# A change to a kernel

A Trainium2 kernel in raw Bass. Each change is traced through the code before it is run; then its result is given, and at the end why.

## The inputs

From the reference program:

~~~python
kernel_name = 'mk_gnn_resnorm_d4_gnn_r32_0ad430'
~~~

The reference program's inputs, by name, type and shape:

~~~text
x: float32 [3125, 128]
src: int32 [53125]
dst: int32 [53125]
edge_attr_20: float32 [53125, 20]
edge_attr_64: float32 [53125, 64]
edge_weight: float32 [53125]
L0_gnn_eps: float32 [4]
L0_gnn_W1: float32 [4, 32, 128]
L0_gnn_b1: float32 [4, 32]
L0_gnn_g1: float32 [4, 32]
L0_gnn_bt1: float32 [4, 32]
L0_gnn_W2: float32 [4, 32, 32]
L0_gnn_b2: float32 [4, 32]
L0_gnn_g2: float32 [4, 32]
L0_gnn_bt2: float32 [4, 32]
L0_gnn_W3: float32 [4, 128, 32]
L0_gnn_b3: float32 [4, 128]
L1_gnn_W1: float32 [128, 320]
L1_gnn_b1: float32 [128]
L1_gnn_W2: float32 [128, 128]
L1_gnn_b2: float32 [128]
L1_gnn_U1: float32 [128, 256]
L1_gnn_c1: float32 [128]
L1_gnn_U2: float32 [128, 128]
L1_gnn_c2: float32 [128]
L2_gnn_W1: float32 [3, 128, 256]
L2_gnn_W2: float32 [3, 256, 128]
L2_gnn_gamma: float32 [3, 256]
L2_gnn_beta: float32 [3, 256]
L2_gnn_t: float32 [3]
L3_gnn_W_in: float32 [128, 128]
L3_gnn_b_in: float32 [128]
L3_gnn_W_f: float32 [128, 20]
L3_gnn_b_f: float32 [128]
L3_gnn_W_out: float32 [128, 128]
L3_gnn_b_out: float32 [128]
~~~

## The kernel

This version passes the check below. Parts that the changes do not touch are left out, as marked.

~~~python
import numpy as np
import concourse.bass as bass
import concourse.mybir as mybir
from contextlib import ExitStack
F32, BF16, F16 = mybir.dt.float32, mybir.dt.bfloat16, mybir.dt.float16
I32, I16 = mybir.dt.int32, mybir.dt.int16
ALU = mybir.AluOpType
ACT = mybir.ActivationFunctionType
AX = mybir.AxisListType
N = 3125
E = 53125
D = 128
P = 125
NT = N // P
NC = E // P
# ... lines 16 to 18 left out
UH = 3
US = 2 * UH
STEPS = (NC + US - 1) // US
AS = 3
ASTEPS = (NC + AS - 1) // AS
PW = 450
PIECES = [(j, j * PW, min(PW, N - j * PW)) for j in range((N + PW - 1) // PW)]
NP = len(PIECES)
ACT_P = [0, 2, 4]
DVE_P = [1, 3, 5, 6]
GL, GH = 4, 32
# ... lines 30 to 34 left out
EPS_BN = 1e-5
EPS_LN = 1e-5
# ... lines 37 to 44 stand in the diff
    def __call__(self, ins):
        self.n += 1
        ins.then_inc(self.sem, 1)
        self.eng.wait_ge(self.sem, self.base + self.n)
        if self.apart:
            self.eng.nop(nofuse=True)
class Words:
    def __init__(self, region, at=0, end=None):
        self.region, self.at, self.end = region, at, end or region.shape[1]
    def __call__(self, rows, cols, dt=F32):
        words = cols if dt in (F32, I32) else (cols + 1) // 2
        ap = self.region[:, self.at:self.at + words]
        self.at += words
        assert self.at <= self.end, (self.at, self.end)
        return (ap if dt == F32 else ap.bitcast(dt))[0:rows, 0:cols]
def build(nc, a, out):
    ctx = ExitStack()
    with ctx, nc.allow_non_contiguous_dma(reason="small columns"):
# ... lines 63 to 67 left out
        def phase(body, *args, **options):
            body(G, *args, **options)
# ... lines 70 to 72 left out
        adj_all = ctx.enter_context(nc.sbuf_tensor("adj", [P, NT * N + 1], F16))
        adj = adj_all[:, 0:NT * N].rearrange("p (s n) -> p s n", n=N)
        work = ctx.enter_context(nc.sbuf_tensor("work", [128, 4 * N], F32))
        small = ctx.enter_context(nc.sbuf_tensor("small", [128, 1256], F32))
        ranges = ctx.enter_context(nc.sbuf_tensor("ranges", [1, NR * NT], I32))
        ident = ctx.enter_context(nc.sbuf_tensor("ident", [128, 128], F32))
        ps = ctx.enter_context(nc.psum_tensor("ps", [128, 8, 512], F32))
        T = [work[:, k * N:(k + 1) * N] for k in range(4)]
        p_rows = nc.dram_tensor("p_rows", (N, D), F32, kind="Internal").ap()
        h_rows = nc.dram_tensor("h_rows", (N, D), F32, kind="Internal").ap()
        edge_rows = nc.dram_tensor("edge_rows", (E, ROW), F32, kind="Internal").ap()
        deg_row = nc.dram_tensor("deg_row", (1, N), F32, kind="Internal").ap()
        x_kept = nc.dram_tensor("x_kept", (D, N), F32, kind="Internal").ap()
# ... lines 86 to 95 left out
        phase(genconv)
        phase(layernorm)
# ... lines 98 to 106 stand in the diff
    nc, a, sem, work, ranges, ident, ps = (G[k] for k in ("nc", "a", "sem", "work", "ranges", "ident", "ps"))
    src_f, dst_f, pos_f, meta = (keep[k] for k in ("src_f", "dst_f", "pos_f", "meta"))
    w_ = Words(work, 0, 6400)
    raw_s, raw_d, raw_r = w_(P, NC, I32), w_(P, NC, I32), w_(P, NC)
    rows_i, rows_f = w_(CR, CJ * P, I32), w_(CR, CJ * P)
# ... lines 112 to 119 stand in the diff
        (NC + 1, F32), (NC + 1, F32), (NC, F32), (NC, BF16)))
    before, rest = w_(P, P, BF16), w_(P, P, BF16)
# ... lines 122 to 125 left out
    with nc.Block() as block:
# ... lines 127 to 133 left out
        def _(eng):
            imprecise = dict(allow_small_or_imprecise_dtypes=True)
            step = Steps(eng, s_p)
            eng.iota(tile_lo, pattern=[[P, NT]], base=0, channel_multiplier=0, **imprecise).then_inc(s_const, 1)
            eng.iota(chunk_id, pattern=[[1, CJ]], base=1, channel_multiplier=CJ, **imprecise).then_inc(s_const, 1)
            eng.iota(bin_id, pattern=[[1, NB]], base=0, channel_multiplier=0, **imprecise).then_inc(s_const, 1)
            eng.memset(ident[:, :], 0.0)
            eng.memset(rest, 1.0).then_inc(s_const, 1)
            step(eng.memset(before, 1.0))
            eng.affine_select(out=ident[:, :], in_=ident[:, :], compare_op=ALU.not_equal, fill=1.0, base=0,
                              pattern=[[-1, 128]], channel_multiplier=1).then_inc(s_const, 1)
            eng.affine_select(out=before, in_=before, compare_op=ALU.is_gt, fill=0.0, base=0,
# ... lines 146 to 149 left out
            eng.partition_all_reduce(keym, keys, CR, bass.bass_isa.ReduceOp.max).then_inc(s_keym, 1)
            with eng.Fori(0, NB // 2) as i:
                for k in range(2):
# ... lines 153 to 156 left out
                    eng.tensor_tensor(pos_f, pos_f, chosen[k], ALU.add).then_inc(s_placed, 1)
                    eng.tensor_copy(bins[:, bass.ds(h + 1, 1)], place[k][0:1, NC:NC + 1]).then_inc(s_bin, 1)
        @block.scalar
        def _(eng):
            with eng.Fori(0, NB // 2) as i:
# ... lines 162 to 165 left out
        def _(eng):
# ... lines 167 to 170 left out
            with eng.Fori(0, NB // 2) as i:
                for k in range(2):
                    eng.wait_ge(s_hot, i * 2 + k + 1)
                    eng.matmul(ps[0:P, 2 * k, 0:NC], before, hot[k], start=True, stop=True)
                    eng.matmul(ps[0:P, 2 * k + 1, 1:NC + 1], rest, hot[k], start=True, stop=True).then_inc(s_rank, 1)
        @block.vector
        def _(eng):
            step = Steps(eng, s_v)
            eng.wait_ge(s_load, 64)
            eng.wait_ge(s_const, 6)
            eng.tensor_copy(src_f[:, 0:NC], raw_s)
# ... lines 182 to 189 stand in the diff
                eng.memset(earlier[k][:, NC:NC + 1], 0.0)
                eng.memset(ps[0:P, 2 * k + 1, 0:1], 0.0)
# ... lines 192 to 195 left out
            eng.tensor_scalar(chunk_rev, chunk_id, -1.0, float(NC + 1), ALU.mult, ALU.add)
# ... lines 197 to 205 left out
            step(eng.tensor_tensor(g3, mn3, lo3, ALU.subtract))
            step(eng.tensor_scalar(g3, g3, float(P), None, ALU.is_lt))
            step(eng.tensor_tensor(h3, h3, g3, ALU.mult))
            step(eng.tensor_tensor(g3, h3, rv3, ALU.mult))
            step(eng.tensor_reduce(keys[:, 0:NT], g3, axis=AX.X, op=ALU.max))
            step(eng.tensor_tensor(g3, h3, id3, ALU.mult))
            eng.tensor_reduce(keys[:, NT:2 * NT], g3, axis=AX.X, op=ALU.max).then_inc(s_keys, 1)
            step(eng.tensor_scalar(whole_b, src_f[:, 0:NC], 1.0 / P, None, ALU.mult))
            step(eng.tensor_copy(hi, whole_b))
            step(eng.tensor_scalar(fixb, hi, float(P), None, ALU.mult))
            step(eng.tensor_tensor(fixb, fixb, src_f[:, 0:NC], ALU.is_gt))
            step(eng.tensor_tensor(hi, hi, fixb, ALU.subtract))
            step(eng.tensor_scalar(fixb, hi, float(P), float(P), ALU.mult, ALU.add))
            step(eng.tensor_tensor(fixb, fixb, src_f[:, 0:NC], ALU.is_le))
            step(eng.tensor_tensor(hi, hi, fixb, ALU.add))
            def hots(k, h):
                eng.tensor_scalar(hot[k], hi, bin_id[:, bass.ds(h, 1)], None, ALU.is_equal).then_inc(s_hot, 1)
            def scan(k, h):
# ... lines 224 to 228 left out
                eng.tensor_tensor_scan(place[k], ps[0:P, 2 * k + 1, 0:NC + 1], earlier[k],
                                       place[1 - k][:, NC:NC + 1], ALU.add, ALU.add).then_inc(s_scan, 1)
# ... lines 231 to 233 left out
                eng.scalar_tensor_tensor(chosen[k], hi, bin_id[:, bass.ds(h, 1)], place[k][:, 0:NC], ALU.is_equal,
                                         ALU.mult).then_inc(s_chosen, 1)
# ... lines 236 to 238 left out
            with eng.Fori(1, NB // 2) as i:
                hots(0, i * 2)
                scan(1, nc.s_assert_within(i * 2 - 1, 1, NB - 1))
                hots(1, i * 2 + 1)
                scan(0, i * 2)
            scan(1, NB - 1)
            eng.wait_ge(s_placed, NB + 2)
            eng.wait_ge(s_bin, NB + 2)
            step(eng.tensor_scalar(whole_b, pos_f, 1.0 / P, None, ALU.mult))
            step(eng.tensor_copy(hi, whole_b))
            step(eng.tensor_scalar(fixb, hi, float(P), None, ALU.mult))
            step(eng.tensor_tensor(fixb, fixb, pos_f, ALU.is_gt))
            step(eng.tensor_tensor(hi, hi, fixb, ALU.subtract))
            step(eng.tensor_scalar(fixb, hi, float(P), float(P), ALU.mult, ALU.add))
            step(eng.tensor_tensor(fixb, fixb, pos_f, ALU.is_le))
            step(eng.tensor_tensor(hi, hi, fixb, ALU.add))
            step(eng.tensor_scalar(fixb, hi, -float(P), None, ALU.mult))
            step(eng.tensor_tensor(fixb, pos_f, fixb, ALU.add))
            step(eng.tensor_scalar(fixb, fixb, float(NC), None, ALU.mult))
            step(eng.tensor_tensor(pos_f, fixb, hi, ALU.add))
            def row(k):
                return table[:, k * NT:(k + 1) * NT]
            def ceil_div(out, x, size):
                step(eng.tensor_scalar(whole, x, 1.0 / size, None, ALU.mult))
                step(eng.tensor_copy(out, whole))
                step(eng.tensor_scalar(fix, out, float(size), None, ALU.mult))
                step(eng.tensor_tensor(fix, fix, x, ALU.is_lt))
                step(eng.tensor_tensor(out, out, fix, ALU.add))
# ... lines 267 to 292 stand in the diff
                                                ("nc", "a", "sem", "work", "ranges", "ident", "ps", "adj"))
    small, edge_rows = G["small"], G["edge_rows"]
    src_f, dst_f, pos_f, meta = (keep[k] for k in ("src_f", "dst_f", "pos_f", "meta"))
    w_, far = Words(work, 0, 6400), Words(work, 8960)
    iota16 = w_(P, N, I16)
    src_hot = [w_(P, N, BF16), w_(P, N, BF16), far(P, N, BF16)]
    dst_hot = [far(P, P, BF16) for _ in range(AS)]
    counts = w_(P, N, F16)
# ... lines 301 to 307 left out
    s_hot, s_free = [sem("hots_ready") for _ in range(AS)], [sem("hots_free") for _ in range(AS)]
# ... lines 309 to 316 left out
    with nc.Block() as block:
        @block.sync
        def _(eng):
            def fill(q):
                for b, (k0, k1) in enumerate(SETS):
# ... lines 322 to 331 left out
        def _(eng):
# ... lines 333 to 335 left out
            def scatter(q):
                for b, (k0, k1) in enumerate(SETS):
# ... lines 338 to 342 left out
                    eng.tensor_copy(idx[:, k0:k1], pos_f[:, bass.ds(c, n)]).then_inc(s_meta[b], 1)
# ... lines 344 to 354 left out
        def _(eng):
            def store(w, g):
                n = len(groups[g])
                at = nc.s_assert_within(w * P - P, 0, N - P) if not isinstance(w, int) else w * P - P
                eng.wait_ge(s_tr, (w - 1) * 4 + g + 1)
                eng.activation(adj[:, groups[g][0]:groups[g][-1] + 1, bass.ds(at, P)],
                               MISC[0:P, 0:128 * n].rearrange("p (b q) -> p b q", q=128)[:, :, 0:P],
                               ACT.Copy).then_inc(s_store, 1)
            def tile(w):
                if not first_of_all(w):
                    for g in range(4):
                        store(w, g)
                eng.wait_ge(s_tile, w + 1)
                for j in on_scalar:
                    _, c0, cw = PIECES[j]
                    eng.activation(counts[:, c0:c0 + cw], ps[0:P, j, 0:cw], ACT.Copy).then_inc(s_cs, 1)
            tile(0)
            with eng.Fori(1, NT) as w:
                tile(nc.s_assert_within(w, 1, NT))
# ... lines 374 to 376 left out
        def _(eng):
# ... lines 378 to 380 left out
            def hots(w, c, t, k):
                if not first_of_all(t):
                    eng.wait_ge(s_free[k], t)
                eng.tensor_scalar(dst_hot[k], iota16[:, bass.ds(w * P, P)], dst_f[:, bass.ds(c + k, 1)],
                                  None, ALU.is_equal)
                eng.tensor_scalar(src_hot[k], iota16, src_f[:, bass.ds(c + k, 1)], None,
                                  ALU.is_equal).then_inc(s_hot[k], 1)
# ... lines 388 to 410 stand in the diff
            with eng.Fori(1, NT - 1) as w:
                tile(w)
            tile(NT - 1)
# ... lines 414 to 419 stand in the diff
                    for j, c0, cw in PIECES:
                        if opens is not None and k == 0 and not first_of_all(opens):
                            if j in on_scalar:
                                eng.wait_ge(s_cs, (opens - 1) * len(on_scalar) + on_scalar.index(j) + 1)
                            else:
                                eng.wait_ge(s_cv, (opens - 1) * len(on_vector) + on_vector.index(j) + 1)
                        ins = eng.matmul(ps[0:P, j, 0:cw], dst_hot[k], src_hot[k][:, c0:c0 + cw],
                                         start=opens is not None and k == 0, stop=False, skip_group_check=True)
                    ins.then_inc(s_free[k], 1)
            def transposes(w, g):
                if first_of_all(w):
                    return
                if g:
                    eng.wait_ge(s_store, (w - 1) * 4 + g)
                for b, s in enumerate(groups[g]):
# ... lines 435 to 442 stand in the diff
                with eng.Fori(2, count - 1) as i:
                    step(before + i)
# ... lines 445 to 450 stand in the diff
            with eng.Fori(1, NT) as w:
                tile(nc.s_assert_within(w, 1, NT))
# ... lines 453 to 456 left out
def gin(G):
# ... lines 458 to 466 left out
    stats, mv, sd, scale, shift, tmp = s_(GH, 6 * NP), s_(GH, 2), s_(GH, 1), s_(GH, 1), s_(GH, 1), s_(GH, 1)
# ... lines 468 to 482 left out
    with nc.Block() as block:
# ... lines 484 to 492 left out
        def _(eng):
# ... lines 494 to 504 left out
            first = once.n
            PER = 12
            with eng.Fori(0, GL) as l:
# ... lines 508 to 517 left out
                for b, s0, s1 in halves:
# ... lines 519 to 522 left out
                    eng.tensor_tensor(parts[:, s0:s1, 2 * GH:3 * GH], rest[:, s0:s1, :],
                                      parts[:, s0:s1, GH:2 * GH], ALU.subtract).then_inc(s_parts, 1)
# ... lines 525 to 528 left out
                for n in range(2):
# ... lines 530 to 539 left out
                    eng.tensor_tensor(shift, vl[:, 3 * n + 2:3 * n + 3], tmp, ALU.subtract).then_inc(s_aff[n], 1)
                for j in DVE_P:
                    _, c0, cw = PIECES[j]
                    eng.wait_ge(s_x, l * NP + j + 1)
                    eng.tensor_scalar(X[:, c0:c0 + cw], ps[:, j, 0:cw], b3l, None, ALU.add).then_inc(s_xv, 1)
# ... lines 545 to 589 left out
                def tile(s, start, last):
                    for j, c0, cw in PIECES:
                        if isinstance(s, int):
                            w, m = parts[:, s, 0:YW - 1], adj[:, s, c0:c0 + cw]
                        else:
                            w = parts[:, bass.ds(s, 1), 0:YW - 1].rearrange("p o c -> p (o c)")
                            m = adj[:, bass.ds(s, 1), c0:c0 + cw].rearrange("p o c -> p (o c)")
                        ins = eng.matmul(ps[0:YW - 1, j, 0:cw], w, m, start=start, stop=last, skip_group_check=True)
                        if last:
                            ins.then_inc(s_sum, 1)
# ... lines 600 to 617 left out
def layernorm(G, save_degree=False):
# ... lines 619 to 624 left out
    s_var, s_sd, s_inv, s_deg = (sem(n) for n in ("variance_ready", "deviation_ready", "inverted", "degree_saved"))
    with nc.Block() as block:
# ... lines 627 to 632 left out
        def _(eng):
            eng.memset(epsc, EPS_LN)
            eng.memset(ones, 1.0 / D).then_inc(s_const, 1)
            for j, c0, cw in PIECES:
                eng.tensor_tensor(z[:, c0:c0 + cw], T[0][:, c0:c0 + cw], z[:, c0:c0 + cw], ALU.add).then_inc(s_z, 1)
            if save_degree:
                eng.wait_ge(s_deg, 16)
            for j, c0, cw in PIECES:
                eng.wait_ge(s_mean, j + 1)
                eng.tensor_tensor(d[:, c0:c0 + cw], z[:, c0:c0 + cw], ps[:, j, 0:cw], ALU.subtract).then_inc(s_d, 1)
            for j, c0, cw in PIECES:
                eng.wait_ge(s_sd, j + 1)
                eng.reciprocal(sq[:, c0:c0 + cw], sq[:, c0:c0 + cw]).then_inc(s_inv, 1)
                eng.wait_ge(s_inv, j + 1)
                eng.tensor_tensor(T[0][:, c0:c0 + cw], d[:, c0:c0 + cw], sq[:, c0:c0 + cw], ALU.mult)
# ... lines 648 to 663 left out
                eng.wait_ge(s_var, j + 1)
                eng.activation(sq[:, c0:c0 + cw], ps[:, j, 0:cw], ACT.Sqrt, bias=epsc).then_inc(s_sd, 1)
# ... lines 666 to 683 stand in the diff
    x, R = T[0], T[2]
    gathered = [T[0][0:P, h * UH * D:(h + 1) * UH * D] for h in range(2)]
    HALVES = range(2)
    q_rows = work[0:P, 4 * N - NT * D:4 * N].rearrange("p (s c) -> p s c", c=D)
    r_ = Words(work, N, 2 * N)
    src_i, dst_f = r_(P, NC + 1, I32), r_(P, NC + 1)
    row_ring = r_(P, US * D)
    rows = [row_ring[:, h * UH * D:(h + 1) * UH * D] for h in HALVES]
    stage = [T[2][0:P, g * 512:(g + 1) * 512] for g in range(5)] + [row_ring[:, 0:512], row_ring[:, 512:640]]
    hots = r_(P, US * P)
    hot = [hots[:, h * UH * P:(h + 1) * UH * P] for h in HALVES]
    dst_i = hots[:, 0:NC].bitcast(I32)
# ... lines 696 to 719 left out
    with nc.Block() as block:
        @block.sync
        def _(eng):
# ... lines 723 to 735 left out
            def body(w, c, q, opens):
                for h in HALVES:
                    if not first_of_all(q):
                        eng.wait_ge(s_prod[h], q)
                    eng.dma_start(attr[h], a["edge_attr_64"][:, bass.ds((c + h * UH) * P, UH * P)]).then_inc(s_attr[h], 16)
            walk(nc, eng, ranges, R_DST, body, lambda q: None)
        @block.gpsimd
        def _(eng):
# ... lines 744 to 751 left out
            def body(w, c, q, opens):
                for h in HALVES:
                    if not first_of_all(q):
                        eng.wait_ge(s_add[h], q)
                        eng.nop(nofuse=True)
                    eng.tensor_copy(idx[h], src_i[:, bass.ds(c + h * UH, UH)]).then_inc(s_idx[h], 1)
                    eng.wait_ge(s_idx[h], q + 1)
                    eng.nop(nofuse=True)
                    for k in range(UH):
                        eng.indirect_dma_start(gathered[h][:, k * D:(k + 1) * D], None, p_rows[:, :],
                                               bass.IndirectOffsetOnAxis(ap=idx[h][:, k:k + 1], axis=0)
                                               ).then_inc(s_g[h], 16)
            walk(nc, eng, ranges, R_DST, body, lambda q: None)
        @block.vector
        def _(eng):
            eng.wait_ge(s_load, 80)
            eng.tensor_copy(dst_f[:, 0:NC], dst_i).then_inc(s_dst, 1)
            for g, tiles in groups:
                n = len(tiles)
                eng.wait_ge(s_rows, g + 1)
                eng.tensor_tensor(q_rows[:, tiles[0]:tiles[-1] + 1, :],
                                  ps[0:P, 4 + g % 4, 0:n * D].rearrange("p (s c) -> p s c", c=D),
                                  b1.unsqueeze(1).to_broadcast([P, n, D]), ALU.add).then_inc(s_q, 1)
# ... lines 775 to 786 left out
            def add(n, h):
                eng.wait_ge(s_prod[h], n)
                eng.wait_ge(s_g[h], n * (16 * UH))
                if h == 1 or not isinstance(n, int):
                    eng.wait_ge(s_tot[h], n - 1 + h)
                eng.tensor_tensor(rows[h], PROD[h], gathered[h], ALU.add).then_inc(s_add[h], 1)
            def split(w, q):
# ... lines 794 to 798 left out
                for k in range(2):
                    eng.tensor_copy(q_part[k], rest).then_inc(s_split, 1)
                    eng.wait_ge(s_split, w * 4 + 2 * k + 1)
                    eng.tensor_tensor(rest, rest, q_part[k], ALU.subtract).then_inc(s_split, 1)
# ... lines 803 to 810 left out
            def body(w, c, q, opens):
                for h in HALVES:
                    hots_of(w, c, q, h)
                if not first_of_all(q):
                    add(q, 1)
                if opens:
                    split(w, q)
                for h in HALVES:
                    transposed(q, h)
                add(q + 1, 0)
            walk(nc, eng, ranges, R_DST, body, lambda q: add(q, 1))
        @block.scalar
        def _(eng):
            for g, tiles in groups:
                eng.wait_ge(s_rows, g + 1)
                eng.activation(stage[g], ps[0:P, g % 4, 0:len(tiles) * D], ACT.Copy).then_inc(s_p, 1)
# ... lines 827 to 835 left out
            def evacuate(w):
                eng.wait_ge(s_tile, w)
                at = nc.s_assert_within(w * P - P, 0, N - P) if not isinstance(w, int) else w * P - P
                eng.activation(R[:, bass.ds(at, P)], SUM, ACT.Copy).then_inc(s_ev, 1)
            def body(w, c, q, opens):
                if not first_of_all(q):
                    relu(q, 1)
                widen(q, 0)
                if opens and not first_of_all(q):
                    evacuate(w)
                widen(q, 1)
                relu(q + 1, 0)
# ... lines 848 to 850 left out
        def _(eng):
# ... lines 852 to 887 left out
            def body(w, c, q, opens):
# ... lines 889 to 909 left out
            def end(q):
                total(q, 1)
                boundary(False).then_inc(s_tile, 1)
# ... lines 913 to 919 left out
    with nc.Block() as block:
# ... lines 921 to 943 left out
        def _(eng):
# ... lines 945 to 947 left out
            for j, c0, cw in PIECES:
                eng.wait_ge(s_o, j + 1)
                eng.tensor_scalar(out[:, c0:c0 + cw], ps[:, j, 0:cw], c2, None, ALU.add)
# ... lines 951 to 955 left out
def genconv(G):
# ... lines 957 to 967 left out
    t_all = s_(D, AL)
    ext, lim, spread, top = s_(D, 2), s_(D, 2), s_(D, 1), s_(D, 1)
# ... lines 970 to 976 stand in the diff
    s_tr, s_hi, s_rest, s_mid, s_parts = (sem(n) for n in ("transposed", "high_ready", "rest_ready", "middle_ready",
                                                           "parts_ready"))
    s_used, s_sum, s_dena, s_denv = (sem(n) for n in ("parts_used", "piece_summed", "den_by_scalar", "den_by_vector"))
    s_inv, s_num, s_agg, s_h = sem("den_step"), sem("sums_combined"), sem("aggregate_step"), sem("node_input_ready")
    s_h1, s_h1o, s_var, s_sd, s_aff, s_r1 = (sem(n) for n in ("hidden_product", "hidden_read_out", "variance",
                                                              "deviation", "affine", "hidden_ready"))
    s_x, s_xa, s_xv, s_fin, s_back = (sem(n) for n in ("x_product", "x_by_scalar", "x_by_vector", "weights_free",
                                                       "x_restored"))
# ... lines 985 to 997 stand in the diff
        return table[:, s * P:(s + 1) * P] if isinstance(s, int) else table[:, bass.ds(s * P, P)]
    with nc.Block() as block:
        @block.sync
        def _(eng):
            eng.dma_start(t_all, a["agg_t"].rearrange("(o l) -> o l", o=1).to_broadcast([D, AL])).then_inc(s_t, 16)
            eng.dma_start(x_kept[:, :], T[0]).then_inc(s_saved, 16)
            with eng.Fori(0, AL) as l:
                eng.wait_ge(s_fin, l + 1)
                eng.dma_start(w1, a["agg_w1"][:, bass.ds(l * AH, AH)]).then_inc(s_w1, 16)
                eng.dma_start(vec, a["agg_vec"][:, bass.ds(l * 4, 4)]).then_inc(s_w1, 16)
                eng.wait_ge(s_h, (l + 1) * NP)
                eng.dma_start(w2, a["agg_w2"][:, bass.ds(l * 2, 2), :]).then_inc(s_w2, 16)
# ... lines 1010 to 1013 left out
        def _(eng):
            with eng.Fori(0, AL) as l:
                eng.wait_ge(s_spread, l + 1)
                eng.nop(nofuse=True)
                eng.partition_all_reduce(top, spread, D, bass.bass_isa.ReduceOp.max).then_inc(s_top, 1)
        @block.vector
        def _(eng):
            once = Steps(eng, s_v)
# ... lines 1022 to 1024 left out
            once(eng.memset(tmp, 0.0))
            eng.wait_ge(s_t, 16)
            eng.wait_ge(s_saved, 16)
            first = once.n
            PER = 18
            with eng.Fori(0, AL) as l:
# ... lines 1031 to 1043 left out
                eng.tensor_scalar(spread, spread, 0.0, float(1 << 19), ALU.max, ALU.min).then_inc(s_spread, 1)
# ... lines 1045 to 1051 left out
                eng.tensor_tensor(before_f, before_f, steps_f, ALU.add).then_inc(s_band, 1)
# ... lines 1053 to 1055 left out
                count, before = bands(eng, l)
                with eng.Fori(0, count) as b:
                    r = before + b
                    zs = Steps(eng, s_agg, r * (NP + 3))
                    for c0, c1 in ((0, P), (P, N)):
                        zc, xc = z[:, c0:c1], x[:, c0:c1]
                        zs(eng.tensor_scalar(zc, xc, 0.0, EPS_MSG, ALU.max, ALU.add))
                        eng.tensor_scalar(zc, zc, t_l, shift_s, ALU.mult, ALU.subtract).then_inc(s_z, 1)
                        eng.wait_ge(s_z, r * 4 + (2 if c0 else 0) + 1)
                        eng.tensor_scalar(zc, zc, 0.0, None, ALU.min).then_inc(s_z, 1)
                    def tile(q, s, k):
                        n = r * (2 * NT) + q * NT + s
                        if q == 1:
                            nf = r * NT + s
                            eng.tensor_scalar(m, tile_cols(x, s), 0.0, EPS_MSG, ALU.max, ALU.add).then_inc(s_m, 1)
                            eng.wait_ge(s_m, nf + 1)
                            eng.wait_ge(s_e, n + 1)
                            eng.tensor_tensor(e[k], e[k], m, ALU.mult).then_inc(s_f, 1)
                            eng.wait_ge(s_f, nf + 1)
                        eng.wait_ge(s_hi, n + 1)
                        eng.tensor_tensor(rest, MISC, parts[k][:, 0:D], ALU.subtract).then_inc(s_rest, 1)
                        eng.wait_ge(s_rest, n + 1)
                        eng.tensor_copy(parts[k][:, D:2 * D], rest).then_inc(s_mid, 1)
                        eng.wait_ge(s_mid, n + 1)
                        eng.tensor_tensor(parts[k][:, 2 * D:3 * D], rest, parts[k][:, D:2 * D],
                                          ALU.subtract).then_inc(s_parts, 1)
                        eng.wait_ge(s_parts, n + 2)
# ... lines 1083 to 1089 stand in the diff
                        ds_(eng.scalar_tensor_tensor(d, ac, 0.0, d, ALU.is_equal, ALU.mult))
                    tiles(eng, lambda s, k, first, last: tile(0, s, k))
                    for i, j in enumerate(DVE_P):
                        _, c0, cw = PIECES[j]
                        eng.wait_ge(s_sum, r * (2 * NP) + j + 2)
# ... lines 1095 to 1102 stand in the diff
                        eng.tensor_tensor(d, ps[:, j, 0:cw], d, ALU.mult).then_inc(s_num, 1)
                        eng.wait_ge(s_num, r * NP + j + 2)
                        zs(eng.tensor_tensor(ac, ac, d, ALU.add))
                    zs(eng.tensor_scalar(shift_s, shift_s, -BAND, None, ALU.add))
                    assert zs.n == NP + 3
                for j, c0, cw in PIECES:
                    eng.tensor_tensor(x[:, c0:c0 + cw], x[:, c0:c0 + cw], acc[:, c0:c0 + cw], ALU.add).then_inc(s_h, 1)
                eng.wait_ge(s_w1, l * 32 + 32)
                for k in range(2):
# ... lines 1112 to 1120 left out
                    step(eng.tensor_tensor(sc, sc, vec[:, k:k + 1], ALU.mult))
                    step(eng.tensor_tensor(tmp, mv[:, 0:1], sc, ALU.mult))
                    eng.tensor_tensor(sh, vec[:, 2 + k:3 + k], tmp, ALU.subtract).then_inc(s_aff, 1)
# ... lines 1124 to 1127 left out
                assert step.n == PER, step.n
        @block.scalar
        def _(eng):
            with eng.Fori(0, AL) as l:
                eng.wait_ge(s_band, l + 1)
                eng.nop(nofuse=True)
                count, before = bands(eng, l)
                with eng.Fori(0, count) as b:
                    r = before + b
                    def exponential(q, s, k, first):
                        n = r * (2 * NT) + q * NT + s
                        eng.wait_ge(s_z, r * 4 + (2 if first else 4))
                        eng.wait_ge(s_tr, n + (2 if first else 1))
# ... lines 1141 to 1149 left out
                    for q in range(2):
                        exponential(q, 0, 0, True)
                        exponential(q, 1, 1, False)
                        def body(s, k, first, last):
                            high(q, s, k, first)
                            if not last and not (isinstance(s, int) and s >= 23):
                                exponential(q, s + 2, k, False)
# ... lines 1157 to 1179 left out
        def _(eng):
# ... lines 1181 to 1183 left out
            with eng.Fori(0, AL) as l:
                eng.wait_ge(s_band, l + 1)
                eng.nop(nofuse=True)
                count, before = bands(eng, l)
# ... lines 1188 to 1246 left out
def interaction(G):
    nc, a, sem, work, small, ranges, ident, ps, T, adj = (
        G[k] for k in ("nc", "a", "sem", "work", "small", "ranges", "ident", "ps", "T", "adj"))
    h_rows, edge_rows = G["h_rows"], G["edge_rows"]
    x, S = T[0], T[2]
    S_late = work[:, 2 * N - P:3 * N]
# ... lines 1253 to 1261 left out
    attr, rel = free(P, US * ROW), free(P, US)
# ... lines 1263 to 1275 left out
    s_half, s_tile, s_ev = sem("half_ready"), sem("tile_summed"), sem("tile_read_out")
    A_MAX = 40.0
# ... lines 1278 to 1292 stand in the diff
            for dst, src in ((w_in, a["int_w_in"]), (w_out, a["int_w_out"]),
                             (b_out, a["int_b_out"].rearrange("(c o) -> c o", o=1)),
# ... lines 1295 to 1306 left out
            for g, tiles in groups:
                eng.wait_ge(s_h, g + 1)
                eng.dma_start(h_view[:, tiles[0]:tiles[-1] + 1, :],
                              stage[g][:, 0:len(tiles) * D].rearrange("p (s c) -> p s c", c=D)).then_inc(s_hrow, 16)
            eng.wait_ge(s_hrow, 16 * len(groups))
        @block.gpsimd
        def _(eng):
# ... lines 1314 to 1333 left out
            def body(w, c, q):
                for h in HALVES:
                    eng.wait_ge(s_msg[h], q + 1)
                    eng.nop(nofuse=True)
                    eng.tensor_copy(idx[h], dst_i[:, bass.ds(c + h * UH, UH)]).then_inc(s_idx[h], 1)
                    eng.wait_ge(s_idx[h], q + 1)
                    eng.nop(nofuse=True)
                    for k in range(UH):
                        eng.indirect_dma_start(gathered[h][:, k * D:(k + 1) * D], None, h_rows[:, :],
                                               bass.IndirectOffsetOnAxis(ap=idx[h][:, k:k + 1], axis=0)
                                               ).then_inc(s_g[h], 16)
            units(eng, body)
        @block.vector
        def _(eng):
# ... lines 1348 to 1351 left out
            for g, tiles in groups:
                n = len(tiles)
                eng.wait_ge(s_rows, g + 1)
                eng.tensor_tensor(stage[g][:, 0:n * D].rearrange("p (s c) -> p s c", c=D),
                                  ps[0:P, g % 4, 0:n * D].rearrange("p (s c) -> p s c", c=D),
                                  b_in.unsqueeze(1).to_broadcast([P, n, D]), ALU.add).then_inc(s_h, 1)
# ... lines 1358 to 1361 left out
            def hots(q):
                eng.wait_ge(s_agg, q + 1)
                for k in range(US):
                    ins = eng.tensor_scalar(hot[k // UH][:, k % UH * P:(k % UH + 1) * P], iota, rel[:, k:k + 1],
                                            at3[:, k, RCUT_C:RCUT_C + 1], ALU.is_equal, ALU.mult)
                ins.then_inc(s_hot, 1)
            def message(q, h):
                eng.wait_ge(s_ln[h], q + 1)
                eng.scalar_tensor_tensor(soft[h], pre[h], -LOG2, soft[h], ALU.add, ALU.max).then_inc(s_soft[h], 1)
                eng.wait_ge(s_soft[h], q + 1)
                eng.wait_ge(s_g[h], (q + 1) * (16 * UH))
                eng.tensor_tensor(msg[h], soft[h], gathered[h], ALU.mult).then_inc(s_msg[h], 1)
            def body(w, c, q):
                hots(q)
                eng.wait_ge(s_hot, q + 1)
                for h in HALVES:
                    eng.wait_ge(s_tr[h], q + 1)
                eng.nop(nofuse=True)
                eng.tensor_copy(attr, row3[:, bass.ds(c, US), :].rearrange("p c f -> p (c f)")).then_inc(s_st, 1)
                eng.wait_ge(s_st, q + 1)
                eng.tensor_scalar(rel, at3[:, :, SRC_C], tile_lo[:, bass.ds(w, 1)], None, ALU.subtract).then_inc(s_rel, 1)
                for h in HALVES:
                    eng.wait_ge(s_tr[h], q + 2)
                    eng.tensor_copy(attr_t[h], TRANS[h]).then_inc(s_at[h], 1)
                for h in HALVES:
                    message(q, h)
                for h in HALVES:
                    eng.wait_ge(s_pre[h], q + 2)
                    eng.wait_ge(s_msg[h], q + 1)
                    eng.tensor_scalar(soft[h], pre[h], A_MAX, None, ALU.min).then_inc(s_min[h], 1)
                eng.wait_ge(s_rel, q + 1)
            q = units(eng, body)
            hots(q)
# ... lines 1395 to 1397 left out
        def _(eng):
            eng.wait_ge(s_half, 1)
            def evacuate(w):
                eng.wait_ge(s_tile, w + 1)
                eng.activation(S_late[:, bass.ds(w * P, P)], SUM, ACT.Copy).then_inc(s_ev, 1)
            def body(w, c, q, first=False):
                for h in HALVES:
                    eng.wait_ge(s_prod[h], q + 1)
                    eng.wait_ge(s_soft[h], q + 1)
                    eng.activation(pre[h], PROD[h], ACT.Copy).then_inc(s_pre[h], 1)
# ... lines 1408 to 1418 stand in the diff
        def _(eng):
            eng.wait_ge(s_load, WEIGHTS)
            for g, tiles in groups:
                if g >= 4:
                    eng.wait_ge(s_h, g - 3)
                for i, s in enumerate(tiles):
# ... lines 1425 to 1436 left out
            def front(q):
                eng.wait_ge(s_st, q + 1)
                for h in HALVES:
                    eng.transpose(TRANS[h], attr[:, h * UH * ROW:(h + 1) * UH * ROW], ident[0:P, 0:P]).then_inc(s_tr[h], 1)
                for h in HALVES:
                    eng.wait_ge(s_at[h], q + 1)
                    eng.wait_ge(s_pre[h], q + 1)
                    eng.matmul(PROD[h], attr_t[h], w_f, start=True, stop=True).then_inc(s_prod[h], 1)
            def totals(q):
                eng.wait_ge(s_hot, q + 1)
                for h in HALVES:
                    eng.wait_ge(s_msg[h], q + 1)
                    for k in range(UH):
                        ins = eng.matmul(SUM, msg[h][:, k * D:(k + 1) * D], hot[h][:, k * P:(k + 1) * P],
                                         start=False, stop=False, skip_group_check=True)
                ins.then_inc(s_agg, 1)
            def first(w, c, q):
# ... lines 1454 to 1467 stand in the diff
                                                "bias_ready"))
    b_low, e = s_(D, 1), T[1]
    with nc.Block() as block:
# ... lines 1471 to 1483 left out
        def _(eng):
            eng.tensor_scalar(b_low, b_out, -LOG2, None, ALU.add).then_inc(s_b, 1)
            for j, c0, cw in PIECES:
                eng.wait_ge(s_o, j + 1)
                eng.tensor_scalar(e[:, c0:c0 + cw], ps[:, j, 0:cw], b_out, A_MAX, ALU.add, ALU.min).then_inc(s_m, 1)
            eng.wait_ge(s_b, 1)
            for j, c0, cw in PIECES:
                eng.wait_ge(s_l, j + 1)
                eng.scalar_tensor_tensor(e[:, c0:c0 + cw], ps[:, j, 0:cw], b_low, e[:, c0:c0 + cw],
                                         ALU.add, ALU.max)
# ... lines 1494 to 1535 left out
~~~

## The check

Each version is built for the chip and then run in the instruction-level simulator with its race detector on. The run must end, and the outputs must be finite and agree with the reference within bounds. A version can fail by a data race, a semaphore race, a deadlock, NaN or inf, wrong values, a read of memory that it has not written, or a refusal by the build. The simulator fills memory that was never written with NaN and refuses most reads of bytes that still belong to an earlier tile.

## Change 1, to the kernel above

~~~diff
--- before.py
+++ after.py
@@ -37,8 +37,9 @@
 BAND = 64.0
 REACH = 70.0
 LOG2 = float(np.log(2.0))
-R_ADJ, R_DST, R_SRC, R_BAND = 0, 3, 6, 9
-NR = 10
+R_ADJ, R_DST, R_SRC, R_BAND = range(4)
+NR = 4
+assert NC < 256 * 256 and (NC + 2) // 3 < 256
 class Steps:
     def __init__(self, eng, sem, base=0, apart=False):
         self.eng, self.sem, self.base, self.n, self.apart = eng, sem, base, 0, apart
@@ -98,9 +99,18 @@
         phase(interaction)
         phase(layernorm)
         phase(store)
-def load_range(eng, ranges, row, w, hi):
-    return [eng.value_load(ranges[0:1, bass.ds(w + NT * (row + k), 1)], min_val=lo, max_val=top)
-            for k, (lo, top) in enumerate(((0, NC), (1, hi), (0, 1 << 20)))]
+def load_range(nc, eng, ranges, row, w, steps, size):
+    word = eng.value_load(ranges[0:1, bass.ds(w + NT * row, 1)], min_val=0, max_val=(NC << 8) + steps)
+    return nc.s_assert_within(word >> 8, 0, NC), nc.s_assert_within(word & 255, 1, steps)
+class Passed:
+    def __init__(self, nc, eng, steps):
+        self.nc, self.eng, self.top = nc, eng, NT * steps
+        self.register = eng.alloc_register(f"steps_{nc.get_next_instruction_name()}")
+        eng.reg_mov(self.register, 0)
+    def now(self):
+        return self.nc.s_assert_within(self.eng.snap(self.register, min_val=1, max_val=self.top), 1, self.top)
+    def add(self, steps):
+        self.eng.reg_add(self.register, self.register, steps)
 def first_of_all(q):
     return isinstance(q, int) and q == 0
 def prepare(G, keep):
@@ -112,8 +122,9 @@
     cmm, tile_lo, chunk_id, chunk_rev = w_(CR, 2 * CJ), w_(CR, NT), w_(CR, CJ), w_(CR, CJ)
     hit, hit2, keys, keym = w_(CR, NT * CJ), w_(CR, NT * CJ), w_(CR, 2 * NT), w_(CR, 2 * NT)
     table, tmp, fix, whole = w_(1, NR * NT), w_(1, NT), w_(1, NT), w_(1, NT, I32)
+    first, steps_n = w_(1, NT), w_(1, NT)
     NB = NT + NT % 2
-    zeros, bin_id, bins = w_(1, NT), w_(P, NB), w_(1, NB + 1)
+    bin_id, bins = w_(P, NB), w_(1, NB + 1)
     hi, fixb, whole_b = w_(P, NC), w_(P, NC), w_(P, NC, I32)
     far = Words(work, 8960)
     place, earlier, chosen, hot = ([far(P, n, dt) for _ in range(2)] for n, dt in (
@@ -182,8 +193,8 @@
             eng.tensor_copy(dst_f[:, 0:NC], raw_d)
             eng.memset(src_f[:, NC:NC + 1], -1.0)
             eng.memset(dst_f[:, NC:NC + 1], -1.0)
-            eng.memset(zeros, 0.0)
             eng.memset(pos_f, 0.0)
+            eng.memset(table, 0.0)
             eng.memset(bins[:, 0:1], 0.0)
             eng.memset(place[1][:, NC:NC + 1], 0.0)
             for k in range(2):
@@ -267,26 +278,23 @@
                 step(eng.tensor_scalar(fix, out, float(size), float(-size), ALU.mult, ALU.add))
                 step(eng.tensor_tensor(fix, fix, x, ALU.is_ge))
                 step(eng.tensor_tensor(out, out, fix, ALU.subtract))
-            def steps_before(k):
-                step(eng.tensor_tensor_scan(row(k + 2), row(k + 1), zeros[0:1, 0:NT], 0.0, ALU.add, ALU.add))
-                step(eng.tensor_tensor(row(k + 2), row(k + 2), row(k + 1), ALU.subtract))
-            def steps_of(k, start, size, least):
-                ceil_div(row(k + 1), tmp, size)
-                step(eng.tensor_scalar(row(k + 1), row(k + 1), float(least), None, ALU.max))
-                step(eng.tensor_scalar(row(k), row(k + 1), -float(size), float(-(-NC // size) * size), ALU.mult, ALU.add))
-                step(eng.tensor_tensor(row(k), row(k), start, ALU.min))
-                steps_before(k)
+            def steps_of(k, size, least):
+                ceil_div(steps_n, tmp, size)
+                step(eng.tensor_scalar(steps_n, steps_n, float(least), None, ALU.max))
+                step(eng.tensor_scalar(row(k), steps_n, -float(size), float(-(-NC // size) * size), ALU.mult, ALU.add))
+                step(eng.tensor_tensor(row(k), row(k), first, ALU.min))
+                step(eng.tensor_scalar(row(k), row(k), 256.0, None, ALU.mult))
+                step(eng.tensor_tensor(row(k), row(k), steps_n, ALU.add))
             eng.wait_ge(s_keym, 1)
-            start = row(R_BAND)
-            step(eng.tensor_scalar(start, keym[0:1, 0:NT], -1.0, float(NC), ALU.mult, ALU.add))
-            step(eng.tensor_tensor(tmp, keym[0:1, NT:2 * NT], start, ALU.subtract))
-            steps_of(R_ADJ, start, AS, 4)
-            steps_of(R_DST, start, US, 2)
+            step(eng.tensor_scalar(first, keym[0:1, 0:NT], -1.0, float(NC), ALU.mult, ALU.add))
+            step(eng.tensor_tensor(tmp, keym[0:1, NT:2 * NT], first, ALU.subtract))
+            steps_of(R_ADJ, AS, 4)
+            steps_of(R_DST, US, 2)
             step(eng.tensor_scalar(tmp, bins[0:1, 0:NT], float(1 - P), None, ALU.add))
-            ceil_div(row(R_BAND), tmp, P)
+            ceil_div(first, tmp, P)
             ceil_div(tmp, bins[0:1, 1:NT + 1], P)
-            step(eng.tensor_tensor(tmp, tmp, row(R_BAND), ALU.subtract))
-            steps_of(R_SRC, row(R_BAND), US, 2)
+            step(eng.tensor_tensor(tmp, tmp, first, ALU.subtract))
+            steps_of(R_SRC, US, 3)
             eng.tensor_copy(ranges[:, :], table)
 def adjacency(G, keep):
     nc, a, sem, work, ranges, ident, ps, adj = (G[k] for k in
@@ -388,23 +396,24 @@
             def at(start, i):
                 return nc.s_assert_within(start + i * AS, 0, NC + 1 - AS)
             def tile(w):
-                start, count, before = load_range(eng, ranges, R_ADJ, w, ASTEPS)
-                top = NT * ASTEPS
-                t = 0 if first_of_all(w) else nc.s_assert_within(before, 1, top)
+                start, count = load_range(nc, eng, ranges, R_ADJ, w, ASTEPS, AS)
+                t = 0 if first_of_all(w) else passed.now()
                 hots(w, at(start, 0), t, AS - 1)
                 with eng.Fori(1, count) as i:
-                    t = nc.s_assert_within(before + i, 1, top)
                     for k in range(AS):
-                        hots(w, at(start, i), t, k)
+                        hots(w, at(start, i), t + i, k)
+                passed.add(count)
                 if not (isinstance(w, int) and w == NT - 1):
-                    begin, _, t = load_range(eng, ranges, R_ADJ, w + 1, ASTEPS)
+                    begin, _ = load_range(nc, eng, ranges, R_ADJ, w + 1, ASTEPS, AS)
+                    t = passed.now()
                     for k in range(AS - 1):
-                        hots(w + 1, at(begin, 0), nc.s_assert_within(t, 1, top), k)
+                        hots(w + 1, at(begin, 0), t, k)
                 eng.wait_ge(s_tile, w + 1)
                 for j in on_vector:
                     _, c0, cw = PIECES[j]
                     eng.tensor_copy(counts[:, c0:c0 + cw], ps[0:P, j, 0:cw]).then_inc(s_cv, 1)
-            begin, _, _ = load_range(eng, ranges, R_ADJ, 0, ASTEPS)
+            passed = Passed(nc, eng, ASTEPS)
+            begin, _ = load_range(nc, eng, ranges, R_ADJ, 0, ASTEPS, AS)
             for k in range(AS - 1):
                 hots(0, at(begin, 0), 0, k)
             tile(0)
@@ -414,6 +423,7 @@
         @block.tensor
         def _(eng):
             eng.wait_ge(s_const, 2)
+            passed = Passed(nc, eng, ASTEPS)
             def step(t, opens=None):
                 for k in range(AS):
                     eng.wait_ge(s_hot[k], t + 1)
@@ -435,8 +445,9 @@
                     ins = eng.transpose(MISC[0:P, b * 128:b * 128 + P], counts[:, s * P:s * P + P], ident16)
                 ins.then_inc(s_tr, 1)
             def tile(w):
-                _, count, before = load_range(eng, ranges, R_ADJ, w, ASTEPS)
-                step(0 if first_of_all(w) else before, opens=w)
+                _, count = load_range(nc, eng, ranges, R_ADJ, w, ASTEPS, AS)
+                before = 0 if first_of_all(w) else passed.now()
+                step(before, opens=w)
                 transposes(w, 0)
                 step(before + 1)
                 transposes(w, 1)
@@ -445,6 +456,7 @@
                 transposes(w, 2)
                 step(before + count - 1)
                 transposes(w, 3)
+                passed.add(count)
                 eng.matmul(ps[0:P, NP - 1, 0:1], zero16, zero16[:, 0:1], start=False, stop=True,
                            skip_group_check=True).then_inc(s_tile, 1)
             tile(0)
@@ -666,18 +678,20 @@
 def walk(nc, eng, ranges, row, body, end):
     def at(start, u):
         return nc.s_assert_within(start + u * US, 0, NC + 1 - US)
-    top = NT * STEPS
-    start, count, _ = load_range(eng, ranges, row, 0, STEPS)
+    passed = Passed(nc, eng, STEPS)
+    start, count = load_range(nc, eng, ranges, row, 0, STEPS, US)
     body(0, at(start, 0), 0, True)
     with eng.Fori(1, count) as u:
-        body(0, at(start, u), nc.s_assert_within(u, 1, top), False)
+        body(0, at(start, u), nc.s_assert_within(u, 1, STEPS), False)
+    passed.add(count)
     with eng.Fori(1, NT) as w:
-        start, count, before = load_range(eng, ranges, row, w, STEPS)
-        body(w, at(start, 0), nc.s_assert_within(before, 1, top), True)
+        start, count = load_range(nc, eng, ranges, row, w, STEPS, US)
+        before = passed.now()
+        body(w, at(start, 0), before, True)
         with eng.Fori(1, count) as u:
-            body(w, at(start, u), nc.s_assert_within(before + u, 1, top), False)
-    _, count, before = load_range(eng, ranges, row, NT - 1, STEPS)
-    end(nc.s_assert_within(before + count, 1, top))
+            body(w, at(start, u), before + u, False)
+        passed.add(count)
+    end(passed.now())
 def edge_mlp(G):
     nc, a, sem, work, small, ranges, ident, ps, T, p_rows, deg_row, x_kept = (
         G[k] for k in ("nc", "a", "sem", "work", "small", "ranges", "ident", "ps", "T", "p_rows", "deg_row", "x_kept"))
@@ -970,7 +984,6 @@
     shift_s, t_l, before_f, steps_f = s_(D, 1), s_(D, 1), s_(1, 1), s_(1, 1)
     stats, mv, sd, scale, shift, tmp, epsc = (s_(D, n) for n in (6 * NP, 2, 1, 2, 2, 1, 1))
     MISC = ps[0:P, 7, 0:D]
-    SL = (N - 1) // 11
     s_saved, s_t, s_w1, s_w2 = sem("x_saved"), sem("t_loaded"), sem("w1_loaded"), sem("w2_loaded")
     s_v, s_spread, s_top, s_band = sem("vector_step"), sem("spread_ready"), sem("spread_reduced"), sem("bands_ready")
     s_z, s_e, s_m, s_f = sem("exponents_ready"), sem("exp_ready"), sem("message_ready"), sem("weighted_ready")
@@ -985,13 +998,11 @@
     def bands(eng, l):
         return [eng.value_load(ranges[0:1, bass.ds(l * 2 + NT * R_BAND + k, 1)], min_val=lo, max_val=1 << 20)
                 for k, lo in ((0, 1), (1, 0))]
-    def tiles(eng, body, middle=None):
+    def tiles(eng, body):
         body(0, 0, True, False)
         with eng.Fori(0, 11) as i:
             body(i * 2 + 1, 1, False, False)
             body(i * 2 + 2, 0, False, False)
-            if middle:
-                middle(i)
         body(23, 1, False, False)
         body(24, 0, False, True)
     def tile_cols(table, s):
@@ -1083,7 +1094,7 @@
                         eng.nop(nofuse=True)
                     def weights(i, c0, cw):
                         d, ac = den[:, bass.ds(c0, cw)], acc[:, bass.ds(c0, cw)]
-                        ds_ = Steps(eng, s_inv, r * 48 + i * 4, apart=True)
+                        ds_ = Steps(eng, s_inv, r * (4 * NT) + i * 4, apart=True)
                         ds_(eng.tensor_scalar(d, d, 1e-31, None, ALU.max))
                         ds_(eng.reciprocal(d, d))
                         ds_(eng.scalar_tensor_tensor(d, d, float(np.exp(REACH)), d, ALU.is_le, ALU.mult))
@@ -1095,8 +1106,10 @@
                         eng.tensor_copy(den[:, c0:c0 + cw], ps[:, j, 0:cw]).then_inc(s_denv, 1)
                     eng.wait_ge(s_denv, r * len(DVE_P) + len(DVE_P))
                     eng.wait_ge(s_dena, r * len(ACT_P) + len(ACT_P))
-                    tiles(eng, lambda s, k, first, last: tile(1, s, k), lambda i: weights(i, i * SL, SL))
-                    weights(11, 11 * SL, N - 11 * SL)
+                    def tile_and_weights(s, k, first, last):
+                        tile(1, s, k)
+                        weights(s, s * P, P)
+                    tiles(eng, tile_and_weights)
                     for j, c0, cw in PIECES:
                         eng.wait_ge(s_sum, r * (2 * NP) + NP + j + 2)
                         d, ac = den[:, c0:c0 + cw], acc[:, c0:c0 + cw]
@@ -1278,15 +1291,21 @@
     half = s_(D, 1)
     SUM, PROD, TRANS = ps[:, 7, 0:P], [ps[0:P, h, 0:UH * D] for h in HALVES], [ps[0:UH * ROW, 2 + h, 0:P] for h in HALVES]
     WEIGHTS = 16 * (4 + 2 * UH)
-    def units(eng, body, first=None):
+    def units(eng, body, first=None, second=None):
+        def at(start, u):
+            return nc.s_assert_within(start + u * US, 0, NC + 1 - US)
+        register = eng.alloc_register(f"steps_{nc.get_next_instruction_name()}")
+        eng.reg_mov(register, 0)
+        peeled = [b for b in (first, second) if b]
         with eng.Fori(0, NT) as w:
-            start, count, before = load_range(eng, ranges, R_SRC, w, STEPS)
-            if first:
-                first(w, nc.s_assert_within(start, 0, NC + 1 - US), before)
-            with eng.Fori(1 if first else 0, count) as u:
-                body(w, nc.s_assert_within(start + u * US, 0, NC + 1 - US), before + u)
-        _, count, before = load_range(eng, ranges, R_SRC, NT - 1, STEPS)
-        return before + count
+            start, count = load_range(nc, eng, ranges, R_SRC, w, STEPS, US)
+            before = eng.snap(register, min_val=0, max_val=NT * STEPS)
+            for u, b in enumerate(peeled):
+                b(w, at(start, u), before + u)
+            with eng.Fori(len(peeled), count) as u:
+                body(w, at(start, u), before + u)
+            eng.reg_add(register, register, count)
+        return eng.snap(register, min_val=1, max_val=NT * STEPS)
     with nc.Block() as block:
         @block.sync
         def _(eng):
@@ -1408,11 +1427,11 @@
                 for h in HALVES:
                     eng.wait_ge(s_min[h], q + 1)
                     eng.activation(soft[h], soft[h], ACT.Exp).then_inc(s_exp[h], 1)
-                if first:
-                    evacuate(w)
                 for h in HALVES:
                     eng.wait_ge(s_exp[h], q + 1)
                     eng.activation(soft[h], soft[h], ACT.Ln, bias=half[0:P, :], scale=0.5).then_inc(s_ln[h], 1)
+                if first:
+                    evacuate(w)
             units(eng, body, lambda w, c, q: body(w, c, q, True))
             evacuate(NT)
         @block.tensor
@@ -1454,14 +1473,17 @@
                 front(q)
                 totals(q)
                 closed()
+            def second(w, c, q):
+                front(q)
                 eng.wait_ge(s_ev, w + 1)
                 eng.nop(nofuse=True)
                 opened()
+                totals(q)
             def body(w, c, q):
                 front(q)
                 totals(q)
             opened()
-            q = units(eng, body, first)
+            q = units(eng, body, first, second)
             totals(q)
             closed()
     s_o, s_e, s_m, s_l, s_b = (sem(n) for n in ("output_product", "exp_ready", "product_bounded", "log_ready",
~~~

### Trace

1. The hunks, in order.
- Constants: rows become 0..3, `NR = 4`, so `ranges` and `table` shrink to 100 words.
- `load_range` reads one packed word (`>> 8`, `& 255`); new `Passed` keeps a step count in an engine register.
- `prepare` buffers: `first`, `steps_n` added, `zeros` removed; `memset(table, 0.0)` replaces `memset(zeros)`.
- `steps_of` packs start·256 + count; R_SRC minimum rises from 2 to 3.
- `adjacency` vector and tensor use `Passed` for `s_free`, `s_hot`.
- `walk` uses `Passed`.
- `genconv`: `SL` and `middle` removed; `weights` runs per tile, `s_inv` base `r * (4 * NT)`.
- `interaction`: `units` counts in a register, with a second peeled step; scalar `evacuate` moves after Ln; tensor's `s_ev` wait and `opened()` move into `second`. Touches SUM (bank 7), `s_ev`, `s_tile`, `s_agg`.

2. Constants. NT = 25, NC = 425, ASTEPS = 142, STEPS = 71. The assert reads 425 < 65536 and 142 < 256, true. The largest word is 425·256 + 142 = 108942, exact in fp32, and the low byte holds every count. Space falls by 150 words in `table` and 25 in `zeros`, and rises by 50.

3. Is `zeros` still read? Its printed uses were the memset and `steps_before`, both removed. Lines 192 to 205 are partly left out.

4. Who writes the new names? `first` is written by `step(eng.tensor_scalar(first, keym...))` before `steps_of`; `steps_n` by `ceil_div(steps_n, tmp, size)`. `ceil_div(first, tmp, P)` writes `first` from `tmp`; `ceil_div(tmp, bins, P)` has input `bins`, so no aliasing arises. Row R_BAND, words 75..99, gets only the memset. It is read by `tensor_copy(ranges, table)` after many `step` waits on the same engine, which cover the earlier memset. The neighbouring memsets write other bytes. The removed scan had only `step` waits on `s_v`, whose count `Steps` keeps itself.

5. Start clamp with minimum 3: start ≤ 426 − 6·count, last unit at start + 6(count−1) ≤ 420 = NC + 1 − US. For R_ADJ: 426 − 3·count + 3(count−1) = 423 = NC + 1 − AS. Both meet the asserts. An extra step covers chunks whose sources lie outside tile w, where `is_equal` against `rel` gives zero.

6. Adjacency vector with counts 6, 7. Tile 0: t = 0, loop uses t + i = 1..5, `passed.add` gives 6, prefetch for tile 1 uses `now()` = 6. Tile 1: t = 6, loop 7..12, then 13. These are the old `before` values. Tile 24 skips the prefetch. Does the snapped `t` go stale? It is consumed in the loop before `passed.add(count)`, and re-snapped afterwards. Tensor: `step(before)`, `before + 1`, `2..count-2`, `before + count - 1`, and the add comes after all of them. `passed` is assigned before `tile(0)` runs on both engines. `now()` with minimum 1 is never called while the register is 0, because `first_of_all(w)` selects the literal.

7. `walk`. Tile 0 uses u, then add; tile w uses `before + u`, then add; `end(passed.now())` receives the total, equal to the old `before + count` of tile 24. Counts are at least 2, so `Fori(1, count)` has a trip.

8. `genconv` weights. `tiles` calls the body for s = 0, then 1..22 in the loop, 23, 24: 25 calls in rising order, 4 `ds_` steps each. Base r·100 + s·4: r = 0, s = 0 waits 1..4; s = 24 waits 97..100; r = 1 starts at 101. The old 48 was 12 calls × 4, so the change of constant agrees. Columns s·125..s·125+124 cover 0..3124 once each. In the loop s = i·2+2 ≤ 22, so `ds(c0, 125)` ends at most at 2875. All of `den` is complete before the first call through `wait_ge(s_denv...)` and `wait_ge(s_dena...)`. The fourth step is stepped before `tensor_tensor(d, ps, d)` reads `d`. The number of `s_inv` increments changes; whether another engine waits on `s_inv` lies in lines left out, and the printed users are vector only.

9. `units` counts. Vector and gpsimd peel nothing: `Fori(0, count)`, q = before + u. Scalar peels one, tensor two, with `Fori(2, count)`, which has at least one trip since the minimum is 3. The final snap is the total Q.

10. Is every sum still in the right tile? `totals(q)` consumes the unit q−1: vector's `hots(q)` uses the `rel` written in body q−1. With before = 0, count 6: `first` runs `totals(0)` (prologue, lines left out) and closes; `second` runs `front(1)`, waits `s_ev ≥ 1`, opens, `totals(1)` adds unit 0. Tile 1: `totals(6)` adds unit 5 of tile 0, closes; `totals(7)` follows `opened()` after `s_ev ≥ 2`. Old code ran close, wait, open, `front(q+1)`, `totals(q+1)`; only `front` crossed the wait. `front` writes banks 0..3, not bank 7, while scalar reads SUM.

11. Is SUM ordered? `evacuate(w)` waits `s_tile ≥ w + 1`; the next PE write to bank 7 is `opened()`, behind `wait_ge(s_ev, w + 1)`. At the end, tile 24's `second` waits `s_ev ≥ 25`, `totals(Q)` and `closed()` raise `s_tile` to 26, and `evacuate(NT)` waits 26. The Trainium skill, PSUM — Partial Sum Buffer, makes any two engines on one bank and quadrant a collision; the two waits separate them here.

12. Can the new order deadlock? Take first unit q. PE `front(q)` gives `s_prod` q+1 as scalar waits. Scalar copies `pre`, Exp, Ln, then waits `s_tile`. `closed()` needs `totals(q)`: `s_hot ≥ q+1`, `s_msg ≥ q+1`, from vector `hots(q)` and `message(q−1)`, which need only scalar's Ln of the previous unit. Scalar's Exp waits `s_min ≥ q+1`, produced in vector body q−1 after `s_pre ≥ q+1`... the count there is `q' + 2` with q' = q−1, so it equals q+1. Vector body q waits `s_tr ≥ q+2` and scalar body q waits `s_prod ≥ q+1`; the offsets depend on prologue increments that are left out. Either way the dependency is tested directly: `front(q+1)` now runs before the `s_ev` wait, so the move only frees PE work earlier. It waits `s_st`, `s_at`, `s_pre ≥ q+2`; with the prologue offset that vector's `q + 2` waits imply, this is scalar's copy in body q, issued before `evacuate`. Moving `evacuate` past Ln adds the need for `s_exp`, scalar's own; Exp already preceded it. Ln needs nothing from PE, so no cycle forms.

13. PROD reuse: `front(q+1)` overwrites PROD[h] after `wait_ge(s_pre[h], q + 1)` at argument q+1, the scalar copy of unit q. TRANS reuse stays behind `s_st`, raised after vector's previous `attr_t` copy and its later stepped work; these waits sit inside `front` and moved with it.

14. Weighing. No certain fault is found. The riskiest new access is `opened()` on bank 7 against scalar's SUM read, closed by `eng.wait_ge(s_ev, w + 1)`. Remaining risks are builder-side: shift and mask on loaded values, register count and register semantics in loops. The forecast is a pass.

Verdict before the run: it passes the check (chance of passing: 70 in 100).

### Result

The version passed the check.

## Why change 1 passed

A near version read memory that it had not written, or went out of bounds:

~~~text
RuntimeError: Attempt to read data for sbuf tensor work (id: 7) accessed memory that's partially uninitialized
~~~

From that version to this one:

~~~diff
--- before.py
+++ after.py
@@ -125,5 +125,5 @@
     first, steps_n = w_(1, NT), w_(1, NT)
     NB = NT + NT % 2
-    zeros, bin_id, bins = w_(1, NT), w_(P, NB), w_(1, NB + 1)
+    bin_id, bins = w_(P, NB), w_(1, NB + 1)
     hi, fixb, whole_b = w_(P, NC), w_(P, NC), w_(P, NC, I32)
     far = Words(work, 8960)
@@ -194,6 +194,6 @@
             eng.memset(src_f[:, NC:NC + 1], -1.0)
             eng.memset(dst_f[:, NC:NC + 1], -1.0)
-            eng.memset(zeros, 0.0)
             eng.memset(pos_f, 0.0)
+            eng.memset(table, 0.0)
             eng.memset(bins[:, 0:1], 0.0)
             eng.memset(place[1][:, NC:NC + 1], 0.0)
~~~

The weak point is the last line of `prepare`, `eng.tensor_copy(ranges[:, :], table)`. It reads all NR·NT = 4·25 = 100 words of `table`, a slice of `work`. `steps_of` writes rows R_ADJ, R_DST and R_SRC, words 0..74.

In the kernel before the change, row R_BAND was written because it served as scratch: `start = row(R_BAND)` and `ceil_div(row(R_BAND), tmp, P)`. The change moves that scratch to `first`, so no computation in `prepare` writes words 75..99 any more. `eng.memset(table, 0.0)` is now their only printed writer before the copy. It runs on the same vector engine, with the `step` waits between it and the copy.

The near version lacks that memset and stops with "sbuf tensor work ... partially uninitialized". The message names the tensor but not the instruction. In the printed code the copy is the only reader of words 75..99, and the added memset is the only change that writes them; 75 written words out of 100 also match "partially". The deciding rule comes from the message: every byte that the access pattern of a `tensor_copy` such as this one reads must have been written, whether or not the value is used later.

On a chip the copy would carry stale words into row R_BAND of `ranges`. Whether `genconv` overwrites them before `bands` loads them lies in left-out lines; not run.

The trace in hindsight. Step 4 decided it: "Row R_BAND, words 75..99, gets only the memset". Step 14 ranked bank 7 as riskiest, but the near version failed on `table`.

Step 12 is likely false at "produced in vector body q−1". By the step's own offset, scalar's copy in body q raises `s_pre` to q+2. The `min` behind `wait_ge(s_pre[h], q + 2)` therefore belongs to vector body q. The same step is false where it says that `hots(q)` and `message(q−1)` "need only scalar's Ln of the previous unit": `hots(q)` also waits `s_agg`, raised by PE's `totals`, and `message` also waits `s_g`, raised by gpsimd's gathers. The call that raises `s_msg` to q+1 is likely `message(q, h)` in vector body q, which handles unit q−1.

Steps 10 to 13 rested on left-out prologue increments and on `opened` and `closed`. Steps 3 and 8 rested on left-out users of `zeros` and `s_inv`. The pass settles these, and the builder doubts on shift, mask and registers, for the build and simulator only.

To carry over. When scratch work moves out of a row of a packed table into a new buffer, list the writers of every row against any copy that reads the whole table. A row that was filled only as a side effect needs its own write before that copy.
